# A change to a kernel

A Trainium2 kernel in raw Bass. Each change is traced through the code before it is run; then its result is given, and at the end why.

## The inputs

From the reference program:

~~~python
kernel_name = 'mk_vit_tower_cls_d1_tok_img768_r4_4e0fca'
~~~

The reference program's inputs, by name, type and shape:

~~~text
x: float32 [64, 224, 224, 3]
cls_tok: float32 [1, 1, 192]
L0_tok_W: float32 [192, 768]
L0_tok_b: float32 [192]
L0_tok_cls_token: float32 [1, 1, 192]
L0_tok_pos_embed: float32 [1, 197, 192]
L0_attn_W_attn: float32 [192, 576]
L0_attn_b_attn: float32 [576]
L0_attn_W_proj: float32 [192, 192]
L0_attn_b_proj: float32 [192]
L0_ffn_phi: float32 [64, 16, 192]
L0_ffn_ln_g: float32 [64, 192]
L0_ffn_ln_b: float32 [64, 192]
L0_ffn_w1: float32 [64, 192, 384]
L0_ffn_b1: float32 [64, 384]
L0_ffn_w2: float32 [64, 384, 192]
L0_ffn_b2: float32 [64, 192]
~~~

## The kernel

This version passes the check below. Parts that the changes do not touch are left out, as marked.

~~~python
from contextlib import ExitStack
import concourse.bass as bass
from concourse import mybir
F32 = mybir.dt.float32
F32R = mybir.dt.float32r
ALU = mybir.AluOpType
ACT = mybir.ActivationFunctionType
AX = mybir.AxisListType
def vit_tower(
    nc: bass.Bass,
    x: bass.AP,
    cls_tok: bass.AP,
    W: bass.AP,
    b: bass.AP,
    cls_token: bass.AP,
    pos_embed: bass.AP,
    W_attn: bass.AP,
    b_attn: bass.AP,
    W_proj: bass.AP,
    b_proj: bass.AP,
    phi: bass.AP,
    ln_g: bass.AP,
    ln_b: bass.AP,
    w1: bass.AP,
    b1: bass.AP,
    w2: bass.AP,
    b2: bass.AP,
    out: bass.AP,
):
    B, IMG, _, CH = x.shape
    EMB, PD = W.shape
    PATCH = 16
    SIDE = IMG // PATCH
    NPATCH = SIDE * SIDE
    TOK = NPATCH + 2
    TT = TOK // 2
    TE = TT + TT % 2
    HP = NPATCH // 2
    HI = SIDE // 2
    PX = PATCH * CH
    HEADS = 12
    WIN = 6
    HS = EMB // HEADS
    HG = 4
    GROUPS = HEADS // HG
    FC = 96
    NX, NPX, _ = phi.shape
    SLOTS = NX * NPX
    SJ = SLOTS // 128
    HID = w1.shape[2]
    HC = HID // 128
    ROWS = B * NPX
    RJ = ROWS // 128
    KC = PD // 128
    CAUS = 3 * TT
    SCALE = float(HS) ** -0.5
    NEG = -1.0e30
    EPS = 1e-5
    EPS_NORM = 1e-6
    assert TOK == 2 * TT and EMB == 2 * FC and SJ * 16 == 128 and RJ == 8 and B % 2 == 0 and NX % 2 == 0
    ctx = ExitStack()
    with ctx:
        def sb(name, shape, dtype=F32):
            return ctx.enter_context(nc.sbuf_tensor(name, shape, dtype))
        def sbp(phase, name, shape, dtype=F32):
            return phase.enter_context(nc.sbuf_tensor(name, shape, dtype))
        def sem(name):
            return ctx.enter_context(nc.semaphore(name))
        def wait_past(eng, signal, value):
            if not (isinstance(value, int) and value <= 0):
                eng.wait_ge(signal, value)
        ctx.enter_context(nc.allow_non_contiguous_dma(reason="small biases, transposed once"))
        xs_d = nc.dram_tensor("xs_scratch", (NX, B, NPX, EMB), F32, kind="Internal").ap()
        ys_d = nc.dram_tensor("ys_scratch", (NX, B, NPX, EMB), F32, kind="Internal").ap()
        ct_d = nc.dram_tensor("combine_scratch", (B, 128, SJ * TOK), F32, kind="Internal").ap()
        h2_d = nc.dram_tensor("residual_scratch", (B, TT, 2 * EMB), F32, kind="Internal").ap()
        ps = ctx.enter_context(nc.psum_tensor("ps", [128, 8, 512], F32))
# ... lines 78 to 80 left out
        WT = sb("WT", [128, KC, EMB])
# ... lines 82 to 111 left out
        S = sbp(phase_a, "S", [TT, HEADS, CAUS])
        mx = sbp(phase_a, "mx", [TT, 2, HEADS])
        PT = sbp(phase_a, "PT", [TT, 3, HEADS, TT])
# ... lines 115 to 124 left out
        LT = sbp(phase_a, "LT", [128, SJ, TOK])
# ... lines 126 to 131 left out
        CT = sbp(phase_a, "CT", [128, SJ, TOK])
        E = sbp(phase_a, "E", [TT, 2, SLOTS])
        rz = sbp(phase_a, "rz", [128, SJ])
        xs = sbp(phase_a, "xs", [128, SJ, EMB])
        DMA_LOADS = sem("setup_loaded")
# ... lines 137 to 164 left out
        N_LOADS = 0
        with nc.Block() as blk:
# ... lines 167 to 181 left out
            N_LOADS = len(loads)
            @blk.sync
            def _(sp):
                sp.wait_ge(s_memset, 1)
                for dst, src in loads:
                    sp.dma_start(dst, src).then_inc(DMA_LOADS, 16)
# ... lines 188 to 206 left out
            def _(dve):
# ... lines 208 to 210 left out
                dve.memset(vaug[:, :, HEADS:, :], 0.0)
                dve.memset(xn2[:, :, :], 1.0)
                dve.memset(xn1T[FC:FC + 1, 0, :], 1.0)
                dve.wait_ge(s_ident, 1)
                dve.tensor_reduce(parity2, ident[:, :].rearrange("p (a c) -> p c a", c=2), AX.X,
                                  ALU.add).then_inc(s_par2, 1)
                dve.tensor_reduce(row_rest, ident[:, :].rearrange("p (s u r) -> p s u r", s=4, u=2)[:, :, 1, :],
                                  AX.XY, ALU.add).then_inc(s_par2, 1)
                dve.wait_ge(s_par2, 2)
                dve.tensor_scalar(minus_rest[:, :], row_rest, -1.0, None, ALU.mult)
                dve.tensor_copy(parity.rearrange("p (a c) -> p a c", c=2),
                                parity2.unsqueeze(1).broadcast_to([128, 64, 2])).then_inc(s_par, 1)
                dve.wait_ge(DMA_LOADS, 16 * N_LOADS)
                for hh in range(2):
                    dve.tensor_copy(wre[:, hh, :].rearrange("p (a b c) -> p a b c", a=PATCH, b=PATCH),
                                    wraw[:, hh, :].rearrange("p (c a b) -> p a b c", a=PATCH, b=PATCH)
                                    ).then_inc(s_reorder, 1)
                for hh in range(2):
                    for qk in range(2):
                        for u in range(2):
                            parts = FC + 1 - hh
                            dve.tensor_scalar(wqk[0:parts, hh, qk, :, u * HS:(u + 1) * HS],
                                              watt[0:parts, hh, qk * EMB:(qk + 1) * EMB].rearrange(
                                                  "p (n r) -> p n r", r=HS),
                                              -1.0 if (qk, u) == (0, 1) else 1.0, None, ALU.mult)
                dve.tensor_tensor(posb[:, :, :], posb[:, :, :], posadd, ALU.add).then_inc(s_posb, 1)
                dve.tensor_tensor(phisq, phin, phin, ALU.mult).then_inc(s_phisq, 1)
                dve.wait_ge(s_phisum, 1)
                dve.tensor_scalar(phirs, ps[:, 0:4, 0:2 * EMB].rearrange("p k (j d) -> p k j d", j=2),
                                  EPS_NORM, None, ALU.add).then_inc(s_phieps, 1)
                dve.wait_ge(s_phipow, 1)
                dve.reciprocal(phihalf, phihalf).then_inc(s_newton, 1)
                dve.wait_ge(s_newton, 1)
                dve.tensor_tensor(phisq, phihalf, phihalf, ALU.mult).then_inc(s_newton, 1)
                dve.wait_ge(s_newton, 2)
                dve.scalar_tensor_tensor(out=phisq, in0=phisq, scalar=-0.5, in1=phirs, op0=ALU.mult,
                                         op1=ALU.mult).then_inc(s_newton, 1)
                dve.wait_ge(s_newton, 3)
                dve.scalar_tensor_tensor(out=phihalf, in0=phisq, scalar=1.5, in1=phihalf, op0=ALU.add,
                                         op1=ALU.mult).then_inc(s_newton, 1)
                dve.wait_ge(s_newton, 4)
                dve.tensor_tensor(phin, phin, phihalf, ALU.mult).then_inc(s_phin, 1)
                dve.wait_ge(s_sT, 1)
                dve.tensor_copy(WT[:, :, :], ps[:, 4:7, 0:2 * EMB].rearrange("p k (c e) -> p k c e", c=2)
                                ).then_inc(s_sE, 1)
                dve.wait_ge(s_sT, 2)
                dve.tensor_copy(gT[:, :, :], ps[0:FC, 7, 0:2 * NX].rearrange("p (c n) -> p c n", c=2))
                dve.tensor_copy(bT[:, :, :], ps[0:FC, 7, 2 * NX:4 * NX].rearrange("p (c n) -> p c n", c=2))
                dve.tensor_copy(b1T[:, :, :], ps[:, 7, 4 * NX:7 * NX].rearrange("p (c n) -> p c n", c=HC)
                                ).then_inc(s_sE, 1)
                dve.wait_ge(s_sT, 3)
                dve.tensor_copy(phiT[:, :, :, :], ps[0:FC, 0:4, :].rearrange("p k n -> p (k n)")
                                ).then_inc(s_sE, 1)
            @blk.scalar
            def _(act):
                act.wait_ge(s_phieps, 1)
                act.activation(phihalf, phirs, ACT.Sqrt).then_inc(s_phipow, 1)
            @blk.tensor
            def _(pe):
                pe.wait_ge(DMA_LOADS, 16 * N_LOADS)
                pe.wait_ge(s_ident, 1)
                pe.wait_ge(s_reorder, 2)
                for k in range(KC):
                    for hh in range(2):
                        mm = pe.transpose(ps[:, 4 + k // 2, (k % 2) * EMB + hh * FC:(k % 2) * EMB + (hh + 1) * FC],
                                          wre[:, hh, k * 128:(k + 1) * 128], ident[0:FC, 0:FC])
                mm.then_inc(s_sT, 1)
                for n, (src, parts, width) in enumerate(
                        [(graw[:, 0:FC], FC, 0), (graw[:, FC:], FC, 0), (braw[:, 0:FC], FC, 0), (braw[:, FC:], FC, 0)]
                        + [(b1raw[:, c * 128:(c + 1) * 128], 128, 0) for c in range(HC)]):
                    mm = pe.transpose(ps[0:parts, 7, n * NX:(n + 1) * NX], src, ident[0:NX, 0:NX])
                mm.then_inc(s_sT, 1)
                pe.wait_ge(s_par, 1)
                pe.wait_ge(s_phisq, 1)
                for k in range(4):
                    mm = pe.matmul(ps[:, k, 0:2 * EMB], parity, phisq[:, 2 * k:2 * k + 2, :],
                                   start=True, stop=True)
                mm.then_inc(s_phisum, 1)
                pe.wait_ge(s_phin, 1)
                pe.wait_ge(s_phieps, 1)
                for hh in range(2):
                    for j in range(SJ):
                        k = hh * SJ + j
                        mm = pe.transpose(ps[0:FC, k // 4, (k % 4) * 128:(k % 4 + 1) * 128],
                                          phin[:, j, hh * FC:(hh + 1) * FC], ident[:, :])
                mm.then_inc(s_sT, 1)
        x_loaded = sem("x_loaded")
        xT_ready = sem("xT_ready")
        xT_copied = sem("xT_copied")
        Z_ready = sem("Z_ready")
        h_ready = sem("h_ready")
        hb_ready = sem("hb_ready")
        st1_ready = sem("st1_ready")
        mv1_ready = sem("mv1_ready")
        ve1_ready = sem("ve1_ready")
        rs1_ready = sem("rs1_ready")
        xn1_ready = sem("xn1_ready")
        xn1T_ready = sem("xn1T_ready")
        xn1T_copied = sem("xn1T_copied")
        qk_ready = sem("qk_ready")
        q_high_ready = sem("q_high_ready")
        q_split = sem("q_split")
        k_high_ready = sem("k_high_ready")
        k_split = sem("k_split")
        v_ready = sem("v_ready")
        v_copied = sem("v_copied")
        S_ready = sem("S_ready")
        S_masked = sem("S_masked")
        mx_ready = sem("mx_ready")
        S_shifted = sem("S_shifted")
        P_ready = sem("P_ready")
        PT_ready = sem("PT_ready")
        PT_copied = sem("PT_copied")
        O_ready = sem("O_ready")
        rden_ready = sem("rden_ready")
        on_ready = sem("on_ready")
        onT_ready = sem("onT_ready")
        onT_copied = sem("onT_copied")
        proj_ready = sem("proj_ready")
        h2_ready = sem("h2_ready")
        h2_stored = sem("h2_stored")
        st2_ready = sem("st2_ready")
        mv2_ready = sem("mv2_ready")
        ve2_ready = sem("ve2_ready")
        rs2_ready = sem("rs2_ready")
        xn2_ready = sem("xn2_ready")
        xn2T_ready = sem("xn2T_ready")
        xn2T_copied = sem("xn2T_copied")
        LT_ready = sem("LT_ready")
        LT_copied = sem("LT_copied")
        smax_ready = sem("smax_ready")
        tpart_ready = sem("tpart_ready")
        tpartT_ready = sem("tpartT_ready")
        tmax_ready = sem("tmax_ready")
        tdiag_ready = sem("tdiag_ready")
        tbc_ready = sem("tbc_ready")
        tbc_copied = sem("tbc_copied")
        U_ready = sem("U_ready")
        CT_ready = sem("CT_ready")
        CT_stored = sem("CT_stored")
        Td_ready = sem("Td_ready")
        TdT_ready = sem("TdT_ready")
        E_ready = sem("E_ready")
        Xs_ready = sem("Xs_ready")
        rz_ready = sem("rz_ready")
        xs_ready = sem("xs_ready")
        xs_stored = sem("xs_stored")
        def seg(bank, width=TOK):
            return ps[:, bank, 0:2 * width].rearrange("p (c t) -> p c t", c=2)
        def head_keys(dst, g):
            return dst[32 * g:32 * (g + 1), :, g, :]
        class pe_att:
            @staticmethod
            def patches(pe, i):
                pe.wait_ge(x_loaded, (i + 1) * (16 * SIDE))
                wait_past(pe, E_ready, 2 * i - 3)
                for k in range(KC):
                    for t in range(2):
                        mm = pe.transpose(ps[:, 3 + k // 2, (k % 2) * NPATCH + t * HP:(k % 2) * NPATCH + (t + 1) * HP],
                                          xin[:, t, k * 128:(k + 1) * 128], ident[0:HP, 0:HP])
                mm.then_inc(xT_ready, 1)
            @staticmethod
            def embed(pe, i):
                pe.wait_ge(xT_copied, i + 1)
                wait_past(pe, S_masked, i * GROUPS * 2)
                for t in range(2):
                    for k in range(KC):
                        mm = pe.matmul(ps[0:TT, 0, t * EMB:(t + 1) * EMB], xT[:, k, t * TT:(t + 1) * TT],
                                       WT[:, k, :], start=(k == 0), stop=(k == KC - 1))
                mm.then_inc(Z_ready, 1)
            @staticmethod
            def turn(pe, i, src, bank, ready, done):
                pe.wait_ge(ready, i + 1)
                for t in range(2):
                    for c in range(2):
                        mm = pe.transpose(ps[0:FC, bank, c * TOK + t * TT:c * TOK + (t + 1) * TT],
                                          src[:, t, c * FC:(c + 1) * FC], ident[0:TT, 0:TT])
                mm.then_inc(done, 1)
            @staticmethod
            def qk(pe, i, j):
                if j == 0:
                    pe.wait_ge(xn1T_copied, i + 1)
                for qk in range(2):
                    for c in range(2):
                        n = FC + 1 - c
                        mm = pe.matmul(ps[:, j, qk * TOK:(qk + 1) * TOK], wqk[0:n, c, qk, HG * j:HG * (j + 1), :],
                                       xn1T[0:n, c, :], start=(c == 0), stop=(c == 1))
                if j == GROUPS - 1:
                    mm.then_inc(qk_ready, 1)
            @staticmethod
            def v(pe, i):
                wait_past(pe, h2_ready, i)
                for t in range(2):
                    for c in range(2):
                        n = FC + 1 - c
                        mm = pe.matmul(ps[0:TT, 4, t * EMB:(t + 1) * EMB], xn1T[0:n, c, t * TT:(t + 1) * TT],
                                       watt[0:n, c, 2 * EMB:3 * EMB], start=(c == 0), stop=(c == 1))
                mm.then_inc(v_ready, 1)
            @staticmethod
            def scores(pe, i, j):
                if j == 0:
                    pe.wait_ge(q_split, i + 1)
                    pe.wait_ge(k_split, i + 1)
                else:
                    pe.wait_ge(S_masked, (i * GROUPS + j) * 2)
                for k, keys in enumerate((k_high, k_rest)):
                    pe.matmul(ps[0:TT, 0, 0:HG * TE], qT[:, j, 0:TT], keys[:, j, :, 0:TE],
                              start=(k == 0), stop=(k == 1))
                for k, keys in enumerate((k_high, k_rest)):
                    for g in range(0, HG, 2):
                        mm = pe.matmul(ps[0:TT, 1 + g // 2, :].rearrange("p (g t) -> p g t", g=2)[:, :, 0:TOK],
                                       qT[:, j, TT:TOK], keys[:, j, g:g + 2, :], start=(k == 0), stop=(k == 1))
                mm.then_inc(S_ready, 1)
            @staticmethod
            def probs_turn(pe, i, j, embedded):
                pe.wait_ge(P_ready, i * GROUPS + j + 1)
                if j == 0:
                    pe.wait_ge(xT_copied, embedded)
                elif j == 1:
                    pe.wait_ge(PT_copied, i * GROUPS + 1)
                else:
                    pe.wait_ge(h_ready, embedded)
                    pe.wait_ge(S_masked, (i + 1) * GROUPS * 2)
                for c in range(3):
                    for g in range(HG):
                        mm = pe.transpose(ps[0:TT, (3, 3, 0)[j] + c, g * TT:(g + 1) * TT],
                                          S[:, HG * j + g, c * TT:(c + 1) * TT], ident[0:TT, 0:TT])
                mm.then_inc(PT_ready, 1)
            @staticmethod
            def weigh(pe, i, part):
                pe.wait_ge(PT_copied, i * GROUPS + 2 + part)
                pe.wait_ge(v_copied, i + 1)
                W1 = HS + 1
                for n in (range(2 * HG), range(2 * HG, HEADS))[part]:
                    for t in range(2):
                        o = ps[0:TT, 3 + t, n * W1:(n + WIN) * W1]
                        for kt in range(t + 1):
                            mm = pe.matmul(o, PT[:, t + kt, n, :], vaug[:, kt, n:n + WIN, :],
                                           start=(kt == 0), stop=(kt == t))
                if part == 1:
                    mm.then_inc(O_ready, 1)
            @staticmethod
            def proj(pe, i):
                pe.wait_ge(onT_copied, i + 1)
                for t in range(2):
                    for c in range(2):
                        mm = pe.matmul(ps[0:TT, 4, t * EMB:(t + 1) * EMB], onT[:, c, t * TT:(t + 1) * TT],
                                       wproj[:, c, :], start=(c == 0), stop=(c == 1))
                mm.then_inc(proj_ready, 1)
        class act_att:
            @staticmethod
            def patches(act, i):
                act.wait_ge(xT_ready, i + 1)
                wait_past(act, Z_ready, i)
                for k in range(3):
                    cp = act.activation(xT[:, 2 * k:2 * k + 2, 2:TOK], seg(3 + k, NPATCH), ACT.Copy)
                cp.then_inc(xT_copied, 1)
            @staticmethod
            def turn(act, i, dst, bank, ready, done, free=None):
                act.wait_ge(ready, i + 1)
                if free is not None:
                    wait_past(act, free, i)
                act.activation(dst[0:FC, :, :], ps[0:FC, bank, 0:2 * TOK].rearrange("p (c t) -> p c t", c=2),
                               ACT.Copy).then_inc(done, 1)
            @staticmethod
            def qk(act, i):
                act.wait_ge(qk_ready, i + 1)
                wait_past(act, S_ready, i * GROUPS)
                act.activation(q_high[:, :, :], ps[:, 0:GROUPS, 0:TOK], ACT.Copy).then_inc(q_high_ready, 1)
                for g in range(HG):
                    act.activation(head_keys(k_high, g), ps[32 * g:32 * (g + 1), 0:GROUPS, TOK:2 * TOK],
                                   ACT.Copy).then_inc(k_high_ready, 1)
            @staticmethod
            def v(act, i):
                act.wait_ge(v_ready, i + 1)
                wait_past(act, O_ready, i)
                act.activation(vaug[:, :, 0:HEADS, 0:HS],
                               ps[0:TT, 4, 0:2 * EMB].rearrange("p (t n r) -> p t n r", t=2, r=HS),
                               ACT.Copy).then_inc(v_copied, 1)
            @staticmethod
            def probs(act, i, j):
                act.wait_ge(S_shifted, i * GROUPS + j + 1)
                s = S[:, HG * j:HG * (j + 1), :]
                act.activation(s, s, ACT.Exp).then_inc(P_ready, 1)
            @staticmethod
            def probs_turn(act, i, j):
                act.wait_ge(PT_ready, i * GROUPS + j + 1)
                if j == 0:
                    wait_past(act, O_ready, i)
                act.activation(PT[:, :, HG * j:HG * (j + 1), :].rearrange("p c g t -> p c (g t)"),
                               ps[0:TT, (3, 3, 0)[j]:(6, 6, 3)[j], 0:HG * TT],
                               ACT.Copy).then_inc(PT_copied, 1)
        def layernorm_stats(dve, i, src, st, mv, src_ready, st_ready, mv_ready):
            dve.wait_ge(src_ready, i + 1)
            for t in range(2):
                s_ = dve.bn_stats(st[:, t, :], src[:, t, :])
            s_.then_inc(st_ready, 1)
            dve.wait_ge(st_ready, i + 1)
            dve.memset(spare[:, :], 0.0)
            for t in range(2):
                s_ = dve.bn_aggr(mv[:, t, :], st[:, t, :])
            s_.then_inc(mv_ready, 1)
        class dve_att:
            @staticmethod
            def embed(dve, i):
                dve.wait_ge(Z_ready, i + 1)
                wait_past(dve, hb_ready, i)
                dve.tensor_tensor(h[:, :, :], ps[0:TT, 0, 0:2 * EMB].rearrange("p (t e) -> p t e", t=2),
                                  posb[:, :, :], ALU.add).then_inc(h_ready, 1)
                layernorm_stats(dve, i, h, st1, mv1, h_ready, st1_ready, mv1_ready)
            @staticmethod
            def norm1(dve, i):
                dve.wait_ge(rs1_ready, i + 1)
                wait_past(dve, xn1T_ready, i)
                for t in range(2):
                    s_ = dve.tensor_scalar(xn1[:, t, :], h[:, t, :], mv1[:, t, 0:1], rs1[:, t:t + 1],
                                           ALU.subtract, ALU.mult)
                s_.then_inc(xn1_ready, 1)
            @staticmethod
            def k(dve, i):
                wait_past(dve, S_ready, i * GROUPS)
                for g in range(HG):
                    dve.wait_ge(k_high_ready, i * HG + g + 1)
                    sp_ = dve.tensor_tensor(head_keys(k_rest, g),
                                            ps[32 * g:32 * (g + 1), 0:GROUPS, TOK:2 * TOK],
                                            head_keys(k_high, g), ALU.subtract)
                sp_.then_inc(k_split, 1)
                dve.wait_ge(q_high_ready, i + 1)
                dve.scalar_tensor_tensor(out=qT[:, :, :], in0=ps[:, 0:GROUPS, 0:TOK],
                                         scalar=minus_rest[:, 0:1], in1=q_high[:, :, :],
                                         op0=ALU.mult, op1=ALU.add).then_inc(q_split, 1)
# ... lines 542 to 567 left out
            @staticmethod
            def weigh(dve, i):
                dve.wait_ge(O_ready, i + 1)
                o = ps[0:TT, 3:5, 0:HEADS * (HS + 1)].rearrange("p t (n r) -> p t n r", n=HEADS)
                dve.reciprocal(rden[:, :, :], o[:, :, :, HS]).then_inc(rden_ready, 1)
                dve.wait_ge(rden_ready, i + 1)
                wait_past(dve, onT_ready, i)
                for t in range(2):
                    m = dve.tensor_tensor(on[:, t, :].rearrange("p (n r) -> p n r", r=HS), o[:, t, :, 0:HS],
                                          rden[:, t, :].unsqueeze(2).broadcast_to([TT, HEADS, HS]), ALU.mult)
                m.then_inc(on_ready, 1)
            @staticmethod
            def resid(dve, i):
                dve.wait_ge(proj_ready, i + 1)
                dve.wait_ge(hb_ready, i + 1)
                wait_past(dve, h2_stored, i * 16)
                dve.tensor_tensor(h2[:, :, :], ps[0:TT, 4, 0:2 * EMB].rearrange("p (t e) -> p t e", t=2),
                                  hb[:, :, :], ALU.add).then_inc(h2_ready, 1)
                layernorm_stats(dve, i, h2, st2, mv2, h2_ready, st2_ready, mv2_ready)
            @staticmethod
            def norm2(dve, i):
                dve.wait_ge(rs2_ready, i + 1)
                wait_past(dve, Xs_ready, i * 4)
                for t in range(2):
                    s_ = dve.tensor_scalar(xn2[:, t, 0:EMB], h2[:, t, :], mv2[:, t, 0:1], rs2[:, t:t + 1],
                                           ALU.subtract, ALU.mult)
                s_.then_inc(xn2_ready, 1)
        def pool_rstd(pool, i, mv, ve, rs, mv_ready, ve_ready, rs_ready, reader):
            pool.wait_ge(mv_ready, i + 1)
            pool.tensor_tensor(ve[:, :], mv[:, :, 1], eps_ln[0:TT, 0:2], ALU.add).then_inc(ve_ready, 1)
            pool.wait_ge(ve_ready, i + 1)
            wait_past(pool, reader, i)
            pool.tensor_tensor(rs[:, :], ve[:, :], minus_half[0:TT, 0:2], ALU.pow).then_inc(rs_ready, 1)
        class pe_moe:
            @staticmethod
            def logits(pe, i, k, v_images):
                if k == 0:
                    pe.wait_ge(xn2T_copied, i + 1)
                    wait_past(pe, tbc_copied, i)
                if k == 1:
                    wait_past(pe, xs_ready, i * 4)
                if k == 3:
                    pe.wait_ge(v_copied, v_images)
                for j in (2 * k, 2 * k + 1):
                    for c in range(2):
                        mm = pe.matmul(ps[:, (5, 6, 7, 4)[k], (j % 2) * TOK:(j % 2 + 1) * TOK], phiT[:, c, j, :],
                                       xn2T[:, c, :], start=(c == 0), stop=(c == 1))
                mm.then_inc(LT_ready, 1)
            @staticmethod
            def tokmax_turn(pe, i):
                pe.wait_ge(tpart_ready, i + 1)
                for t in range(2):
                    mm = pe.transpose(ps[0:TT, 5, t * 128:(t + 1) * 128], tok_part[:, t * TT:(t + 1) * TT],
                                      ident[:, :])
                mm.then_inc(tpartT_ready, 1)
            @staticmethod
            def tokmax_spread(pe, i):
                pe.wait_ge(tdiag_ready, i + 1)
                for t in range(2):
                    mm = pe.matmul(ps[:, 5, 256 + t * TT:256 + (t + 1) * TT], ones[:, :], tok_diag[:, t, :],
                                   start=True, stop=True)
                mm.then_inc(tbc_ready, 1)
            @staticmethod
            def shifted_turn(pe, i):
                pe.wait_ge(Td_ready, 2 * (i + 1))
                pe.wait_ge(LT_copied, (i + 1) * 4)
                for t in range(2):
                    for j in range(SJ):
                        mm = pe.transpose(ps[0:TT, 4 + 2 * t + j // 4, (j % 4) * 128:(j % 4 + 1) * 128],
                                          Td[:, j, t * TT:(t + 1) * TT], ident[:, :])
                mm.then_inc(TdT_ready, 1)
            @staticmethod
            def dispatch(pe, i, k):
                if k == 0:
                    pe.wait_ge(E_ready, 2 * (i + 1))
                if k >= 2:
                    pe.wait_ge(xs_ready, i * 4 + k - 1)
                for j in (2 * k, 2 * k + 1):
                    for t in range(2):
                        mm = pe.matmul(ps[:, 6 + k % 2, (j % 2) * (EMB + 1):(j % 2 + 1) * (EMB + 1)],
                                       E[:, t, j * 128:(j + 1) * 128], xn2[:, t, :],
                                       start=(t == 0), stop=(t == 1))
                mm.then_inc(Xs_ready, 1)
        class act_moe:
            @staticmethod
            def logits(act, i, k):
                act.wait_ge(LT_ready, i * 4 + k + 1)
                if k == 0:
                    wait_past(act, U_ready, i)
                    wait_past(act, tpart_ready, i)
                act.activation(LT[:, 2 * k:2 * k + 2, :], seg((5, 6, 7, 4)[k]), ACT.Copy).then_inc(LT_copied, 1)
            @staticmethod
            def spread(act, i):
                act.wait_ge(tbc_ready, i + 1)
                wait_past(act, U_ready, i)
                act.activation(tok_bc[:, :], ps[:, 5, 256:256 + TOK], ACT.Copy).then_inc(tbc_copied, 1)
            @staticmethod
            def combine(act, i):
                act.wait_ge(U_ready, i + 1)
                act.activation(CT[:, :, :], CT[:, :, :], ACT.Exp).then_inc(CT_ready, 1)
            @staticmethod
            def dispatch(act, i):
                act.wait_ge(TdT_ready, i + 1)
                wait_past(act, Xs_ready, i * 4)
                for t in range(2):
                    act.activation(E[:, t, :], ps[0:TT, 4 + 2 * t:6 + 2 * t, :].rearrange("p k n -> p (k n)"),
                                   ACT.Exp).then_inc(E_ready, 1)
        class dve_moe:
            @staticmethod
            def slotmax(dve, i, half):
                js = slice(half * SJ // 2, (half + 1) * SJ // 2)
                dve.wait_ge(LT_copied, i * 4 + 2 * (half + 1))
                dve.tensor_reduce(slot_max[:, js], LT[:, js, :], AX.X, ALU.max).then_inc(smax_ready, 1)
            @staticmethod
            def shift(dve, i, half):
                js = slice(half * SJ // 2, (half + 1) * SJ // 2)
                dve.wait_ge(smax_ready, 2 * i + half + 1)
                wait_past(dve, TdT_ready, i)
                dve.tensor_tensor(Td[:, js, :], LT[:, js, :],
                                  slot_max[:, js].unsqueeze(2).broadcast_to([128, SJ // 2, TOK]),
                                  ALU.subtract).then_inc(Td_ready, 1)
            @staticmethod
            def tokpart(dve, i):
                wait_past(dve, tpartT_ready, i)
                dve.tensor_reduce(tok_part[:, :], LT[:, :, :].rearrange("p j t -> p t j"), AX.X,
                                  ALU.max).then_inc(tpart_ready, 1)
            @staticmethod
            def tokmax(dve, i):
                dve.wait_ge(tpartT_ready, i + 1)
                dve.tensor_reduce(tok_max[:, :], ps[0:TT, 5, 0:256].rearrange("p (t n) -> p t n", t=2), AX.X,
                                  ALU.max).then_inc(tmax_ready, 1)
                dve.wait_ge(tmax_ready, i + 1)
                for t in range(2):
                    d = dve.tensor_scalar(tok_diag[:, t, :], ident[0:TT, 0:TT], tok_max[:, t:t + 1], None,
                                          ALU.mult)
                d.then_inc(tdiag_ready, 1)
            @staticmethod
            def dispatch(dve, i, k):
                n = i * 4 + k + 1
                o = seg(6 + k % 2, EMB + 1)
                dve.wait_ge(Xs_ready, n)
                dve.reciprocal(rz[:, 2 * k:2 * k + 2], o[:, :, EMB]).then_inc(rz_ready, 1)
                dve.wait_ge(rz_ready, n)
                if k == 0:
                    wait_past(dve, xs_stored, i * 16)
                dve.tensor_tensor(xs[:, 2 * k:2 * k + 2, :], o[:, :, 0:EMB],
                                  rz[:, 2 * k:2 * k + 2].unsqueeze(2).broadcast_to([128, 2, EMB]),
                                  ALU.mult).then_inc(xs_ready, 1)
        def load_x(sp, i):
            for r in range(SIDE):
                src = x[i, r * PATCH:(r + 1) * PATCH, :, :].rearrange(
                    "a (j b) c -> j a (b c)", j=SIDE)
                p0 = (r % HI) * SIDE
                dst = xin[p0:p0 + SIDE, r // HI, :].rearrange("p (a f) -> p a f", a=PATCH)
                sp.dma_start(dst, src).then_inc(x_loaded, 16)
        PE_ORDER = ["a.s0", "m.dturn", "a.s1", "e.patches", "m.x0", "a.s2", "a.p0", "m.x1", "e.embed", "a.p1",
                    "a.p2", "a.w0", "e.turn1", "m.tokmax", "a.w1", "m.spread", "e.q0", "a.turno", "e.q1", "m.x2",
                    "a.proj", "m.x3", "e.q2", "a.turn2", "e.v", "l.0", "l.1", "l.2", "l.3"]
        ACT_ORDER = ["m.dturn", "e.patches", "a.s0", "a.p0", "a.s1", "a.s2", "a.p1", "a.p2", "e.turn1",
                     "m.spread", "a.turno", "m.combine", "a.turn2", "e.v", "e.qk", "l.0", "l.1", "l.2", "l.3"]
        DVE_ORDER = ["m.slot0", "m.shift0", "m.slot1", "m.shift1", "a.s0", "a.s1", "a.s2", "m.x0", "e.embed", "m.x1",
                     "e.norm1", "m.tokpart", "m.tokmax", "a.weigh", "m.x2", "a.proj", "a.turn2", "m.x3", "e.k"]
        def run_pe(pe, i, parts):
            for s in PE_ORDER:
                if s[0] not in parts:
                    continue
                if s == "e.patches":
                    pe_att.patches(pe, i + 1)
                elif s == "e.embed":
                    pe_att.embed(pe, i + 1)
                elif s == "e.turn1":
                    wait_past(pe, xs_ready, 4 * i - 2)
                    pe_att.turn(pe, i + 1, xn1, 7, xn1_ready, xn1T_ready)
                elif s in ("e.q0", "e.q1", "e.q2"):
                    pe_att.qk(pe, i + 1, int(s[3]))
                elif s == "e.v":
                    pe_att.v(pe, i + 1)
                elif s in ("a.s0", "a.s1", "a.s2"):
                    pe_att.scores(pe, i, int(s[3]))
                elif s in ("a.p0", "a.p1", "a.p2"):
                    pe_att.probs_turn(pe, i, int(s[3]), i + 2 if "e" in parts else B)
                elif s in ("a.w0", "a.w1"):
                    pe_att.weigh(pe, i, int(s[3]))
                elif s == "a.turno":
                    pe_att.turn(pe, i, on, 3, on_ready, onT_ready)
                elif s == "a.proj":
                    pe_att.proj(pe, i)
                elif s == "a.turn2":
                    pe_att.turn(pe, i, xn2, 3, xn2_ready, xn2T_ready)
                elif s[0] == "l":
                    pe_moe.logits(pe, i, int(s[2]), i + 2 if "e" in parts else B)
                elif s == "m.tokmax":
                    pe_moe.tokmax_turn(pe, i - 1)
                elif s == "m.spread":
                    pe_moe.tokmax_spread(pe, i - 1)
                elif s == "m.dturn":
                    pe_moe.shifted_turn(pe, i - 1)
                elif s[:3] == "m.x":
                    pe_moe.dispatch(pe, i - 1, int(s[3]))
        def run_act(act, i, parts):
            for s in ACT_ORDER:
                if s[0] not in parts:
                    continue
                if s == "e.patches":
                    act_att.patches(act, i + 1)
                elif s == "e.turn1":
                    wait_past(act, v_ready, i + 1)
                    act_att.turn(act, i + 1, xn1T, 7, xn1T_ready, xn1T_copied)
                elif s == "e.qk":
                    act_att.qk(act, i + 1)
                elif s == "e.v":
                    act_att.v(act, i + 1)
                elif s in ("a.s0", "a.s1", "a.s2"):
                    act_att.probs(act, i, int(s[3]))
                elif s in ("a.p0", "a.p1", "a.p2"):
                    act_att.probs_turn(act, i, int(s[3]))
                elif s == "a.turno":
                    wait_past(act, proj_ready, i)
                    act_att.turn(act, i, onT, 3, onT_ready, onT_copied)
                elif s == "a.turn2":
                    wait_past(act, LT_ready, i * 4)
                    act_att.turn(act, i, xn2T, 3, xn2T_ready, xn2T_copied)
                elif s[0] == "l":
                    act_moe.logits(act, i, int(s[2]))
                elif s == "m.spread":
                    act_moe.spread(act, i - 1)
                elif s == "m.combine":
                    act_moe.combine(act, i - 1)
                elif s == "m.dturn":
                    act_moe.dispatch(act, i - 1)
        def run_dve(dve, i, parts):
            for s in DVE_ORDER:
                if s[0] not in parts:
                    continue
                if s == "e.embed":
                    dve_att.embed(dve, i + 1)
                elif s == "e.norm1":
                    dve_att.norm1(dve, i + 1)
                elif s == "e.k":
                    dve_att.k(dve, i + 1)
                elif s in ("a.s0", "a.s1", "a.s2"):
                    dve_att.softmax(dve, i, int(s[3]))
                elif s == "a.weigh":
                    dve_att.weigh(dve, i)
                elif s == "a.proj":
                    dve_att.resid(dve, i)
                elif s == "a.turn2":
                    dve_att.norm2(dve, i)
                elif s in ("m.slot0", "m.slot1"):
                    dve_moe.slotmax(dve, i - 1, int(s[6]))
                elif s == "m.tokpart":
                    dve_moe.tokpart(dve, i - 1)
                elif s == "m.tokmax":
                    dve_moe.tokmax(dve, i - 1)
                elif s in ("m.shift0", "m.shift1"):
                    dve_moe.shift(dve, i - 1, int(s[7]))
                elif s[:3] == "m.x":
                    dve_moe.dispatch(dve, i - 1, int(s[3]))
        def pool_combine(pool, i):
            pool.wait_ge(tbc_copied, i + 1)
            pool.wait_ge(LT_copied, (i + 1) * 4)
            wait_past(pool, CT_stored, i * 16)
            pool.tensor_tensor(CT[:, :, :], LT[:, :, :],
                               tok_bc[:, :].unsqueeze(1).broadcast_to([128, SJ, TOK]),
                               ALU.subtract).then_inc(U_ready, 1)
        def run_pool(pool, i, parts):
            if "e" in parts:
                pool_rstd(pool, i + 1, mv1, ve1, rs1, mv1_ready, ve1_ready, rs1_ready, xn1_ready)
            if "m" in parts:
                pool_combine(pool, i - 1)
            if "a" in parts:
                pool_rstd(pool, i, mv2, ve2, rs2, mv2_ready, ve2_ready, rs2_ready, xn2_ready)
            if "e" in parts:
                wait_past(pool, h2_ready, i + 1)
                pool.tensor_tensor(hb[:, :, :], h[:, :, :],
                                   bproj[:, :].unsqueeze(1).broadcast_to([TT, 2, EMB]),
                                   ALU.add).then_inc(hb_ready, 1)
        def run_sp(sp, i, parts, load=True):
            if load:
                sp.wait_ge(xT_ready, i + 2)
                load_x(sp, i + 2)
            if "m" in parts:
                wait_past(sp, CT_ready, i)
                sp.dma_start(ct_d[i - 1], CT[:, :, :].rearrange("p j t -> p (j t)")).then_inc(CT_stored, 16)
                wait_past(sp, xs_ready, i * 4)
                sp.dma_start(xs_d[:, i - 1, :, :].rearrange("n (a j) d -> n a (j d)", a=2),
                             xs[:, :, :].rearrange("q j d -> q (j d)")).then_inc(xs_stored, 16)
            if "a" in parts:
                sp.wait_ge(h2_ready, i + 1)
                sp.dma_start(h2_d[i], h2[:, :, :].rearrange("p t e -> p (t e)")).then_inc(h2_stored, 16)
        def all_turns(eng, run):
            run(eng, -1, "e")
            run(eng, 0, "ael")
            run(eng, 1, "amel")
            with eng.Fori(2, B - 1) as i:
                run(eng, i, "amel")
            run(eng, B - 1, "aml")
            run(eng, B, "m")
        with nc.Block() as blk:
            @blk.sync
            def _(sp):
                load_x(sp, 0)
                run_sp(sp, -1, "e")
                run_sp(sp, 0, "ael")
                run_sp(sp, 1, "amel")
                with sp.Fori(2, B - 2) as i:
                    run_sp(sp, i, "amel")
                run_sp(sp, B - 2, "amel", load=False)
                run_sp(sp, B - 1, "aml", load=False)
                run_sp(sp, B, "m", load=False)
                sp.wait_ge(xs_stored, B * 16)
                sp.wait_ge(CT_stored, B * 16)
                sp.wait_ge(h2_stored, B * 16)
            @blk.tensor
            def _(pe):
                all_turns(pe, run_pe)
            @blk.scalar
            def _(act):
                all_turns(act, run_act)
            @blk.vector
            def _(dve):
                all_turns(dve, run_dve)
            @blk.gpsimd
            def _(pool):
                all_turns(pool, run_pool)
# ... lines 893 to 923 left out
        NH = 2 * HC
        def load_rows(sp, n, u):
            wait_past(sp, ehn_ready, n - 1)
            sp.dma_start(ein[u][:, :, :].rearrange("r j d -> r (j d)"),
                         xs_d[n].rearrange("b p d -> (b p) d").rearrange("(r j) d -> r (j d)", j=RJ)
                         ).then_inc(e_loaded[u], 16)
        def load_weights(sp, n, u):
            wait_past(sp, Y_copied, (n - 1) * 4)
            sp.dma_start(ew1[u][:, :, :], w1[n].rearrange("(c p) f -> p c f", p=FC)).then_inc(w_loaded[u], 16)
            sp.dma_start(ew2[u][:, :, :], w2[n].rearrange("(c p) f -> p c f", p=128)).then_inc(w_loaded[u], 16)
            sp.dma_start(eb2[u][:, :], b2[n].partition_broadcast(128)).then_inc(w_loaded[u], 16)
        def store_expert(sp, n):
            sp.wait_ge(Y_copied, (n + 1) * 4)
            sp.dma_start(ys_d[n].rearrange("b p d -> (b p) d").rearrange("(r j) d -> r (j d)", j=RJ),
                         ys[:, :, :].rearrange("r j d -> r (j d)")).then_inc(ys_stored, 16)
        def run_sp_experts(sp, n, u, rows=True, weights=True):
            if rows:
                load_rows(sp, n + 2, u)
            if weights:
                load_weights(sp, n + 1, 1 - u)
            store_expert(sp, n)
# ... lines 945 to 964 left out
        def expert_pre_pe(pe, n):
            pe.wait_ge(ehn_ready, n + 1)
            wait_past(pe, ehT_copied, n * 4)
            for c in range(2):
                for hh in range(2):
                    for t in range(4):
                        mm = pe.transpose(ps[0:FC, 2 * c + hh, t * 128:(t + 1) * 128],
                                          ehn[:, 4 * hh + t, c * FC:(c + 1) * FC], ident[:, :])
                    mm.then_inc(ehT_ready, 1)
        def expert_pre_act(act, n, u):
            act.wait_ge(col_ready, n + 1)
            wait_past(act, H_ready, n * NH)
            for c in range(2):
                for hh in range(2):
                    act.wait_ge(ehT_ready, n * 4 + 2 * c + hh + 1)
                    act.activation(ehT[:, c, hh * 512:(hh + 1) * 512], ps[0:FC, 2 * c + hh, :], ACT.Identity,
                                   bias=col[u][0:FC, 2 + c:3 + c], scale=col[u][0:FC, c:c + 1]
                                   ).then_inc(ehT_copied, 1)
        def expert_pe(pe, n, u, k):
            pe.wait_ge(w_loaded[u], k * 48)
            pe.wait_ge(ehT_copied, (n + 1) * 4)
            for m in range(NH):
                if m >= 2:
                    pe.wait_ge(H_copied, n * NH + m - 1)
                else:
                    wait_past(pe, H_copied, n * NH)
                for c in range(2):
                    mm = pe.matmul(ps[:, 4 + m % 2, :], ew1[u][:, c, (m // 2) * 128:(m // 2 + 1) * 128],
                                   ehT[:, c, (m % 2) * 512:(m % 2 + 1) * 512], start=(c == 0), stop=(c == 1))
                mm.then_inc(H_ready, 1)
        def expert_act(act, n, u):
            wait_past(act, Y_ready, n * 4)
            for m in range(NH):
                act.wait_ge(H_ready, n * NH + m + 1)
                act.activation(hid[:, m // 2, (m % 2) * 512:(m % 2 + 1) * 512], ps[:, 4 + m % 2, :], ACT.Gelu,
                               bias=col[u][:, 4 + m // 2:5 + m // 2]).then_inc(H_copied, 1)
# ... lines 1001 to 1013 left out
        def expert_dve(dve, n, u):
            wait_past(dve, ys_stored, n * 16)
            for m in range(4):
                dve.wait_ge(Y_ready, n * 4 + m + 1)
                dve.tensor_tensor(ys[:, 2 * m:2 * m + 2, :],
                                  ps[:, 6 + m % 2, 0:2 * EMB].rearrange("p (t e) -> p t e", t=2),
                                  eb2[u][:, :].unsqueeze(1).broadcast_to([128, 2, EMB]),
                                  ALU.add).then_inc(Y_copied, 1)
        with nc.Block() as blk:
            @blk.sync
            def _(sp):
                load_rows(sp, 0, 0)
                load_weights(sp, 0, 0)
                load_rows(sp, 1, 1)
                for u in range(2):
                    run_sp_experts(sp, u, u)
                with sp.Fori(1, NX // 2 - 1) as i:
                    for u in range(2):
                        run_sp_experts(sp, 2 * i + u, u)
                run_sp_experts(sp, NX - 2, 0, rows=False)
                run_sp_experts(sp, NX - 1, 1, rows=False, weights=False)
                sp.wait_ge(ys_stored, NX * 16)
# ... lines 1036 to 1053 left out
            def _(act):
                expert_pre_act(act, 0, 0)
                for u in range(2):
                    expert_act(act, u, u)
                    expert_pre_act(act, u + 1, 1 - u)
                with act.Fori(1, NX // 2 - 1) as i:
                    for u in range(2):
                        expert_act(act, 2 * i + u, u)
                        expert_pre_act(act, 2 * i + u + 1, 1 - u)
                expert_act(act, NX - 2, 0)
                expert_pre_act(act, NX - 1, 1)
                expert_act(act, NX - 1, 1)
# ... lines 1066 to 1081 left out
            def _(pool):
                with pool.Fori(0, NX) as n:
                    pool.wait_ge(emv_ready, n + 1)
                    pool.tensor_tensor(eve[:, :], emv[:, :, 1], eps_ln[:, :], ALU.add).then_inc(eve_ready, 1)
                    pool.wait_ge(eve_ready, n + 1)
                    pool.tensor_tensor(ers[:, :], eve[:, :], minus_half[:, :], ALU.pow).then_inc(ers_ready, 1)
        phase_b.close()
        YW = EMB + 1
        NB = 4
# ... lines 1091 to 1101 left out
        def load_comb(sp, i, u):
            sp.dma_start(cct[u].rearrange("p j t -> p (j t)"), ct_d[i]).then_inc(c_loaded[u], 16)
            sp.dma_start(cys[u][:, :, 0:EMB], ys_d[:, i, :, :].rearrange("n (a j) d -> n a (j d)", a=2)
                         ).then_inc(c_loaded[u], 16)
            sp.dma_start(ch2[u][:, :, :].rearrange("p t e -> p (t e)"), h2_d[i]).then_inc(c_loaded[u], 16)
        def store_out(act, i, u):
            act.wait_ge(cout_ready, i + 1)
            for t in range(2):
                act.dma_start(out[i, t * TT:(t + 1) * TT, :], cout[u][:, t, :]).then_inc(out_stored[u], 16)
        def comb_pe(pe, i, u, k):
            pe.wait_ge(c_loaded[u], k * 48)
            wait_past(pe, cout_ready, i - NB + 1)
            for t in range(2):
                for j in range(SJ):
                    mm = pe.matmul(ps[0:TT, u, t * YW:(t + 1) * YW], cct[u][:, j, t * TT:(t + 1) * TT],
                                   cys[u][:, j, :], start=(j == 0), stop=(j == SJ - 1))
            mm.then_inc(comb_ready, 1)
        def comb_dve(dve, i, u, k):
            dve.wait_ge(c_loaded[u], k * 48)
            dve.wait_ge(comb_ready, i + 1)
            dve.reciprocal(crd[u][:, :], ps[0:TT, u, 0:2 * YW].rearrange("p (t e) -> p t e", t=2)[:, :, EMB]
                           ).then_inc(crd_ready, 1)
            dve.wait_ge(crd_ready, i + 1)
            wait_past(dve, out_stored[u], (k - 1) * 32)
            for t in range(2):
                o = dve.scalar_tensor_tensor(out=cout[u][:, t, :], in0=ps[0:TT, u, t * YW:t * YW + EMB],
                                             scalar=crd[u][:, t:t + 1], in1=ch2[u][:, t, :],
                                             op0=ALU.mult, op1=ALU.add)
            o.then_inc(cout_ready, 1)
        with nc.Block() as blk:
            @blk.sync
            def _(sp):
                sp.wait_ge(ones_set, NB)
                for u in range(NB):
                    load_comb(sp, u, u)
                with sp.Fori(0, B // NB - 1) as i:
                    for u in range(NB):
                        sp.wait_ge(cout_ready, NB * i + u + 1)
                        load_comb(sp, NB * i + NB + u, u)
            @blk.scalar
            def _(act):
                with act.Fori(0, B // NB) as i:
                    for u in range(NB):
                        store_out(act, NB * i + u, u)
                for u in range(NB):
                    act.wait_ge(out_stored[u], B // NB * 32)
            @blk.tensor
            def _(pe):
                pe.wait_ge(ones_set, NB)
                for u in range(NB):
                    comb_pe(pe, u, u, 1)
                with pe.Fori(1, B // NB) as i:
                    for u in range(NB):
                        comb_pe(pe, NB * i + u, u, i + 1)
            @blk.vector
            def _(dve):
                for u in range(NB):
                    dve.memset(cys[u][:, :, :], 1.0).then_inc(ones_set, 1)
                for u in range(NB):
                    comb_dve(dve, u, u, 1)
                with dve.Fori(1, B // NB) as i:
                    for u in range(NB):
                        comb_dve(dve, NB * i + u, u, i + 1)
_INS = ['x', 'cls_tok', 'L0_tok_W', 'L0_tok_b', 'L0_tok_cls_token', 'L0_tok_pos_embed', 'L0_attn_W_attn',
        'L0_attn_b_attn', 'L0_attn_W_proj', 'L0_attn_b_proj', 'L0_ffn_phi', 'L0_ffn_ln_g', 'L0_ffn_ln_b',
        'L0_ffn_w1', 'L0_ffn_b1', 'L0_ffn_w2', 'L0_ffn_b2']
_OUTS = [((64, 198, 192), 'float32')]
def kernel(**inputs):
# ... lines 1170 to 1175 left out
    for name in _INS:
        a = _np.ascontiguousarray(inputs[name])
        arrays[f"in_{name}_dram"] = a
        args.append(nc.dram_tensor(f"in_{name}_dram", a.shape, _mybir.dt.from_np(a.dtype), kind="ExternalInput").ap())
    for i, (shape, dtype) in enumerate(_OUTS):
        dt = _mybir.dt.from_np(_np.dtype(dtype))
        args.append(nc.dram_tensor(f"out_{i}_dram", shape, dt, kind="ExternalOutput").ap())
# ... lines 1183 to 1187 left out
~~~

## The check

Each version is built for the chip and then run in the instruction-level simulator with its race detector on. The run must end, and the outputs must be finite and agree with the reference within bounds. A version can fail by a data race, a semaphore race, a deadlock, NaN or inf, wrong values, a read of memory that it has not written, or a refusal by the build. The simulator fills memory that was never written with NaN and refuses most reads of bytes that still belong to an earlier tile. The race detector takes semaphore waits and drains, with what follows from them, as order. Queue order serves between TensorE's matmuls and transposes, except in the row-tile case below; on another engine it does not order a compute instruction's write after an earlier compute instruction's read, whatever the distance. It also counts as data races, when nothing orders them, two engines on one PSUM bank and 32-partition quadrant, reads included; two matmuls from different row tiles of one tiling mode into one bank and quadrant; and two Pool instructions in which different Q7 cores both read or both write the same 16 partitions, the cores being counted from each operand's start partition. A wait on an engine's compute instruction covers its earlier compute instructions. Most reads of SBUF or PSUM bytes last written under another tensor's name are refused, padding included.

## Change 1, to the kernel above

~~~diff
--- before.py
+++ after.py
@@ -363,6 +363,7 @@
             @staticmethod
             def patches(pe, i):
                 pe.wait_ge(x_loaded, (i + 1) * (16 * SIDE))
+                wait_past(pe, v_copied, i)
                 wait_past(pe, E_ready, 2 * i - 3)
                 for k in range(KC):
                     for t in range(2):
@@ -720,13 +721,13 @@
                 p0 = (r % HI) * SIDE
                 dst = xin[p0:p0 + SIDE, r // HI, :].rearrange("p (a f) -> p a f", a=PATCH)
                 sp.dma_start(dst, src).then_inc(x_loaded, 16)
-        PE_ORDER = ["a.s0", "m.dturn", "a.s1", "e.patches", "m.x0", "a.s2", "a.p0", "m.x1", "e.embed", "a.p1",
-                    "a.p2", "a.w0", "e.turn1", "m.tokmax", "a.w1", "m.spread", "e.q0", "a.turno", "e.q1", "m.x2",
-                    "a.proj", "m.x3", "e.q2", "a.turn2", "e.v", "l.0", "l.1", "l.2", "l.3"]
-        ACT_ORDER = ["m.dturn", "e.patches", "a.s0", "a.p0", "a.s1", "a.s2", "a.p1", "a.p2", "e.turn1",
-                     "m.spread", "a.turno", "m.combine", "a.turn2", "e.v", "e.qk", "l.0", "l.1", "l.2", "l.3"]
+        PE_ORDER = ["a.s0", "m.dturn", "a.s1", "e.patches", "m.x0", "a.s2", "a.p0", "m.x1", "e.embed", "a.p1", "a.p2",
+                    "a.w0", "e.turn1", "m.tokmax", "a.w1", "m.spread", "e.q0", "a.turno", "e.q1", "e.q2", "a.proj",
+                    "m.x2", "m.x3", "a.turn2", "e.v", "l.0", "l.1", "l.2", "l.3"]
+        ACT_ORDER = ["m.dturn", "e.patches", "a.s0", "a.p0", "a.s1", "a.s2", "a.p1", "a.p2", "e.turn1", "m.spread",
+                     "a.turno", "e.qk", "m.combine", "a.turn2", "e.v", "l.0", "l.1", "l.2", "l.3"]
         DVE_ORDER = ["m.slot0", "m.shift0", "m.slot1", "m.shift1", "a.s0", "a.s1", "a.s2", "m.x0", "e.embed", "m.x1",
-                     "e.norm1", "m.tokpart", "m.tokmax", "a.weigh", "m.x2", "a.proj", "a.turn2", "m.x3", "e.k"]
+                     "e.norm1", "m.tokpart", "m.tokmax", "a.weigh", "a.proj", "m.x2", "a.turn2", "e.k", "m.x3"]
         def run_pe(pe, i, parts):
             for s in PE_ORDER:
                 if s[0] not in parts:
~~~

### Trace

1. The hunks, in order.
 - Hunk 1, `pe_att.patches`: adds `wait_past(pe, v_copied, i)` ahead of transposes into banks 3, 4, 5.
 - Hunk 2, PE_ORDER: `e.q2` (bank 2) moves ahead of `a.proj` (bank 4); `m.x2` (bank 6) moves behind `a.proj`.
 - ACT_ORDER: `e.qk` (reads banks 0-2, writes q_high, k_high) moves from behind `e.v` to just behind `a.turno`, ahead of `m.combine`, `a.turn2`, `e.v`.
 - DVE_ORDER: `m.x2` moves behind `a.proj`; `e.k` moves ahead of `m.x3`, which is now last. No buffer or shape changes.

2. New wait, first trips. Turn -1 calls `patches(pe, 0)`, value 0, skipped. Turn 0 calls `patches(pe, 1)`, value 1, met by ACT's `e.v` for image 0 in turn -1. That instruction needs v_ready 1, which PE issues at the end of its turn -1. For a middle trip at i=5, `patches(pe, 6)` needs v_copied 6 (images 0 to 5); image 5's copy is in ACT's turn 4, and PE turn 4's `l.3` already waited for `i + 2` = 6. The last trip, in turn B-2, needs B-1 copies, again earlier. The wait cannot hang.

3. Why it matters: could patches in turn 0 overwrite bank 4 under ACT's `e.v` read? With `e.qk` ahead of `e.v`, q_split 1 no longer implies that copy is done, and turn -1 has no `l.3`. The added `wait_ge(v_copied, 1)` orders exactly this pair.

4. PE `e.q2` earlier. Bank 2's earlier users are the scores, read by DVE (softmax is partly left out; its S_masked signal is awaited by `a.p2`), and `a.p2`, read by ACT through `ps[0:TT, 0:3, ...]`. `e.q0` waits for xn1T_copied i+2, and ACT's `e.turn1` follows its `a.p2`, so the ACT read is finished. DVE's embed read of bank 0 precedes norm1, hence xn1_ready, hence the same chain. The xn1T input is whole by then. Bank 2 is free at `e.q2`.

5. ACT `e.qk` earlier. It waits for qk_ready i+2, and for S_ready (i+1)*3 before overwriting q_high and k_high. At i=2: qk_ready 4, S_ready 9. The old k_high was read by the PE scores of image 2 and by DVE's subtraction; scores waited on both splits, so S_ready 9 covers those readers and q_high's reader. ACT's write after its own earlier writes follows from the same chain.

6. Could ACT and DVE collide in banks 0-2? ACT copies q on all quadrants first, then keys on quadrant g, incrementing k_high_ready each time. DVE waits `k_high_ready, i * HG + g + 1` before reading quadrant g, by which time ACT is on quadrant g+1 or beyond. The q read by DVE comes after the last such wait and after q_high_ready. Disjoint at every moment. The next PE write of those banks, `a.s0`, waits for q_split and k_split.

7. PE `m.x2` and `m.x3`, turn i, image i-1. `m.x2` waits for xs_ready 4(i-1)+1, so bank 6 from `m.x0` has been read; `m.x3` waits for 4(i-1)+2, so bank 7 from `m.x1` is free. Bank 7 also held `e.turn1`; its ACT reader is covered by the xn1T_copied wait in `e.q0`, earlier on PE. Both increments come from DVE's `m.x0`, `m.x1`, which did not move. For i=1 the values are 1 and 2.

8. Deadlock around `a.proj`. PE `a.proj` waits for onT_copied from ACT `a.turno`, which precedes ACT `e.qk`. DVE `a.proj` needs proj_ready, issued by PE before `m.x2`; the older hb_ready; and h2_stored i*16, from SP turn i-1. SP turn i-1's preceding waits need xs_ready 4(i-1), reached when DVE finished turn i-1. DVE `m.x2` then needs Xs_ready 4(i-1)+3, from PE after `a.proj`. Forward only.

9. DVE `a.turn2` needs rs2_ready and Xs_ready 4i, all four dispatch matmuls of image i-1. PE's `m.x3` needs only two xs copies, and stands ahead of PE's `a.turn2`. So norm2 does not depend on DVE's late `m.x3`, and the xn2 overwrite follows its PE readers.

10. DVE `e.k` before `m.x3`: does anything loop? `e.k` needs ACT `e.qk`, which needs PE `e.q2`; none needs `m.x3`. PE `e.q1`/`e.q2` lie behind PE `a.turno`, needing DVE `a.weigh`, also ahead. PE `l.1` needs xs_ready 4i, i.e. DVE `m.x3`, which comes after `e.k` with all its inputs already produced. ACT `l.1` waits in turn. SP's xs store also follows `m.x3`; the next DVE wait on xs_stored is `m.x0` of turn i+1. All close.

11. ACT `m.combine` is now behind `e.qk`. Pool's combine needs tbc_copied from ACT `m.spread`, still earlier, and CT_stored for earlier images. Nothing on the path to qk_ready needs CT_ready; SP is merely later. ACT `l.0` still waits for U_ready before overwriting LT.

12. Bank 7 after DVE's tail: q_split used to follow `m.x3` and no longer covers its read. The next writer is `l.2`, after `l.1`'s xs_ready wait. Bank 6 is rewritten by `l.1` itself. The next turn's `m.dturn` also waits for Td_ready, incremented on DVE after `m.x3`.

13. Lost same-engine ordering. Formerly `e.k` waited on ACT work behind `a.turn2`, which proved norm2's reads of h2, mv2 finished. Is resid(i+1) still ordered after them? DVE's `m.slot0` in turn i+1 waits for LT_copied, which follows LT_ready, xn2T_copied, xn2T_ready and xn2_ready. Covered. The rz and xs reuse next turn follows xs_stored or the LT chain through `l.1`; rz[0:2] is written before the xs_stored wait, yet `m.slot1` waited for LT_copied of k=3, behind `l.1`'s xs_ready 4i.

14. Bank 4 in sequence: PE proj, DVE resid (h2_ready), PE `e.v` waits `h2_ready, i` with i+1, ACT copies, `l.3` waits v_copied. Bank 3: ACT onT copy precedes proj through onT_copied, so PE `a.turn2` may write. vaug is rewritten only after O_ready i+1. ACT's later `e.v` also precedes next turn's `e.turn1`, which waits for v_ready.

15. Tail turns. B-1 ("aml") has no `e`, so the orders reduce to proj, x2, x3, turn2 on PE and proj, x2, turn2, x3 on DVE; step 9 holds. `l.3` waits for B v copies, made by turn B-2. Turn B has `m` only, x0 to x3 in order. expert_pe2, expert_pre_dve and kernel are partly left out and the diff does not touch them.

16. Weighing. No cycle, unordered pair or new operand was found. The riskiest new access is the patches write of bank 4 in turn 0 against ACT's now later `e.v` read, and `wait_past(pe, v_copied, i)` closes it; next is the late `m.x3` read, closed by `wait_past(pe, xs_ready, i * 4)`. The forecast is a pass.

Verdict before the run: it passes the check (chance of passing: 93 in 100).

### Result

The version passed the check.

## Why change 1 passed

A near version failed with a data race:

~~~text
PsumBankConflict: PSUM bank conflict (core 0): PE WRITE(ps) and the earlier Activation READ(ps) both use PSUM bank 4, partitions 0-31, and nothing orders them: the earlier instruction is Activation instruction #11 and engine PE is only synchronized with Activation instructions through #10.
Prior Instruction I-1397 : ACT Activation wait:S[v_ready]>=1 out=[dt.float32@vaug_set:[[578, 99], [289, 2], [17, 12], [1, 16]]] in=[dt.float32@ps_set+2048:[[4096, 99], [1, 384]], 0, 1, 0] func=ActivationFunctionType.Copy  update:S[v_copied]++1
[cut]
~~~

From that version to this one:

~~~diff
--- before.py
+++ after.py
@@ -364,4 +364,5 @@
             def patches(pe, i):
                 pe.wait_ge(x_loaded, (i + 1) * (16 * SIDE))
+                wait_past(pe, v_copied, i)
                 wait_past(pe, E_ready, 2 * i - 3)
                 for k in range(KC):
~~~

The easiest break is PSUM bank 4 at the start of turn 0. `e.v` for image 0 copies `ps[0:TT, 4, ...]` into `vaug`. In turn 0, `patches(pe, 1)` transposes into bank `3 + k // 2`, which is bank 4 for k = 2 and 3.

The starting kernel had `e.v` ahead of `e.qk` on ACT. The q_split and k_split waits in `a.s0` therefore also covered the copy. The new ACT_ORDER puts `e.v` behind `e.qk`, and turn -1 ("e") has no `l.3` with its v_copied wait. Only `wait_past(pe, v_copied, i)` then orders the pair, with value 1.

The near version lacks only that line. Its message names I-1397, waiting on v_ready 1, as Activation instruction #11, with PE synchronized through #10. The printed ACT code agrees: one Sqrt, three patch copies, one xn1T copy and five q/k copies make ten, and the v copy is the eleventh. The PE write is not identified; it is likely the image 1 transpose.

The rule is in the message and in the Trainium skill's PSUM page: two engines on one bank and quadrant need an order. In later turns `l.3` of the previous turn already waits for i + 1 copies.

On a chip. No chip run of this version is shown, and a pass in the simulator leaves that open.

The trace in hindsight. The forecast was right, and step 3 decided it: it named the pair, the lost q_split cover, the missing `l.3` in turn -1 and the line that restores order. The near version's message bears that out. The recounts hold: v_copied 6 at i=5, S_ready 9 at i=2, xs_ready 1 and 2 for `m.x2` and `m.x3` at i=1. The pass settles, for the checker, the deadlock questions of steps 8 to 11 and the late `m.x3` read of steps 12 and 13. Step 4 leans in part on softmax, which is partly left out, for the S_masked signal.

To carry over. When a reorder on one engine moves a PSUM read behind the instruction whose semaphore used to cover it, find the bank's next writer on the other engine and check its waits in the first turn too, where a steady-state wait such as the one in `l.3` has not run yet.
